# A change to a kernel

A Trainium2 kernel in raw Bass. Each change is traced through the code before it is run; then its result is given, and at the end why.

## The inputs

From the reference program:

~~~python
kernel_name = 'mk_xattn_seq_d1_seqx_r2_59d396'
~~~

The reference program's inputs, by name, type and shape:

~~~text
x: float32 [16, 100, 640]
ctx_768: float32 [16, 722, 384]
L0_xattn_Wq: float32 [640, 640]
L0_xattn_Wk: float32 [384, 640]
L0_xattn_Wv: float32 [384, 640]
L0_xattn_Wq_ca: float32 [4, 640]
L0_xattn_Wk_ca: float32 [384, 640]
L0_xattn_Wv_ca: float32 [384, 640]
L0_xattn_Wout: float32 [640, 640]
L0_xattn_b_out: float32 [640]
~~~

## The kernel

This version passes the check below. Parts that the changes do not touch are left out, as marked.

~~~python
from contextlib import ExitStack
import concourse.bass as bass
from concourse import mybir
F32 = mybir.dt.float32
F32R = mybir.dt.float32r
ALU = mybir.AluOpType
ACT = mybir.ActivationFunctionType
AX = mybir.AxisListType
B, S, H = 16, 100, 640
HEADS = 8
D = H // HEADS
C = 384
T = 4
KEYS = 722 - T
# ... lines 15 to 20 stand in the diff
KT = 6
KP = (KEYS + KT - 1) // KT
KPAD = KT * KP
HALF = KPAD // 2
MT = (R + 127) // 128
RH = R // 2
GT = 4 * S
# ... lines 28 to 31 left out
def raw(ap):
    return ap.bitcast(F32)
def wait_apart(eng, sem, value, passed):
    eng.wait_ge(sem, value)
    eng.sem_inc(passed, 1)
def products(a, b):
    return ((a[0], b[0]), (a[0], b[1]), (a[1], b[0]))
def build(nc, x, xT, encT, encN, caT, asel, Wq, WqT, WkT, Wv, WqcaBD, Wkca, Wvca, Wout, bout, out):
    q_d = nc.dram_tensor("q_split", [2, H, NT], F32R).ap()
    g_d = nc.dram_tensor("g_split", [2, HT, NT], F32R).ap()
    wk_d = nc.dram_tensor("wk_split", [2, H, C], F32R).ap()
# ... lines 43 to 53 stand in the diff
        project_queries(nc, xT, Wq, WqcaBD, q_d, g_d)
        attend(nc, Wv_s, ident, headmask, wbig, x, encT, encN, asel, q_d, g_d, wk_d, wo_d, v2_d, m_d, hs_d)
        project_out(nc, wbig, x, bout, hs_d, out)
def prepare_weights(nc, wbig, Wv_s, ident, headmask, caT, WqT, WkT, Wv, Wkca, Wvca, Wout,
                    wk_d, wo_d, v2_d, m_d):
    with ExitStack() as ctx:
        def sb(name, shape, dt=F32):
            return ctx.enter_context(nc.sbuf_tensor(name, shape, dt))
        def sem(name):
            return ctx.enter_context(nc.semaphore(name))
# ... lines 64 to 89 left out
        v2 = [sb(f"v2_{p}", [B * T, H], F32R) for p in "hl"]
        M = [sb(f"M_{p}", [D, B, HEADS, HT], F32R) for p in "hl"]
        psum = [ctx.enter_context(nc.psum_tensor(f"psw{j}", [128, 512], F32)) for j in range(4)]
        s_raw = [sem(f"s_raw{j}") for j in range(RING)]
        s_hi, s_lo = sem("s_hi"), sem("s_lo")
        s_const = sem("s_const")
# ... lines 96 to 98 left out
        s_st = sem("s_st")
# ... lines 100 to 103 left out
        with nc.Block() as block:
            @block.sync
            def _(sp):
# ... lines 107 to 122 left out
                for p in range(2):
                    sp.dma_start(raw(m_d[p].rearrange("b d n -> d b n")),
                                 raw(M[p][:, :, :, :].rearrange("d b a n -> d b (a n)"))).then_inc(s_st, 16)
                sp.wait_ge(s_st, 16 * STORES)
            @block.gpsimd
            def _(pool):
                nc.gpsimd.memset(ident[:, :], 0.0).then_inc(s_const, 1)
                nc.gpsimd.memset(headmask[:, :], 1.0).then_inc(s_const, 1)
# ... lines 131 to 141 stand in the diff
                return psum[h1 % 4][0:D, :].rearrange("d (h b t) -> d h b t", h=HEADS, b=B)
            @block.scalar
            def _(act):
                def high(k):
                    n = order[k]
                    act.wait_ge(s_raw[k % RING], 16 * (k // RING + 1))
                    nc.scalar.activation(split[n][0], rawview(n), ACT.Copy).then_inc(s_hi, 1)
# ... lines 149 to 165 left out
                def low(k):
                    n = order[k]
                    dve.wait_ge(s_hi, k + 1)
                    nc.vector.tensor_tensor(split[n][1], rawview(n), split[n][0], ALU.subtract).then_inc(s_lo, 1)
# ... lines 170 to 216 left out
def project_queries(nc, xT, Wq, WqcaBD, q_d, g_d):
    with ExitStack() as ctx:
        def sb(name, shape, dt=F32):
            return ctx.enter_context(nc.sbuf_tensor(name, shape, dt))
        def sem(name):
            return ctx.enter_context(nc.semaphore(name))
# ... lines 223 to 231 left out
        ps = [ctx.enter_context(nc.psum_tensor(f"psq{j}", [128, 512], F32)) for j in range(NP)]
        s_w, s_whi, s_wlo, s_xr = sem("s_w"), sem("s_whi"), sem("s_wlo"), sem("s_xr")
        s_xhi, s_xlo, s_q, s_qhi, s_qlo, s_qst = (sem(n) for n in ("s_xhi", "s_xlo", "s_q", "s_qhi", "s_qlo", "s_qst"))
        s_pass = sem("s_pass")
        STORES = 4
        x_view = xT.rearrange("(c p) n -> p c n", p=128)
        with nc.Block() as block:
# ... lines 239 to 243 left out
                def store(g):
                    wait_apart(sp, s_qlo, NP * g + NP, s_pass)
                    for p in range(2):
                        sp.dma_start(raw(q_d[p].rearrange("(c p) n -> p c n", p=128)[:, :, bass.ds(g * GT, GT)]),
                                     raw(qs[p][:, :, :])).then_inc(s_qst, 16)
                        sp.dma_start(raw(g_d[p][:, bass.ds(g * GT, GT)]), raw(gs[p][:, :])).then_inc(s_qst, 16)
# ... lines 250 to 293 left out
            def _(pe):
                pe.wait_ge(s_wlo, 2)
                def group(g, first):
                    for j in range(NP):
# ... lines 298 to 300 left out
                        M = 128 if j < FT else HT
# ... lines 302 to 312 left out
def attend(nc, Wv_s, ident, headmask, wbig, x, encT, encN, asel, q_d, g_d, wk_d, wo_d, v2_d, m_d, hs_d):
    with ExitStack() as ctx:
        def sb(name, shape, dt=F32):
            return ctx.enter_context(nc.sbuf_tensor(name, shape, dt))
        def pair(name, shape):
            return [sb(f"{name}_{p}", shape, F32R) for p in "hl"]
        def sem(name):
            return ctx.enter_context(nc.semaphore(name))
        PRING = 3
# ... lines 322 to 324 left out
        eT, eN = pair("encT", [128, CT, KEYS]), pair("encN", [KP, KT, C])
        qk = pair("qk", [128, CT, R])
        P = [sb(f"probs{j}", [128, KPAD]) for j in range(PRING)]
# ... lines 328 to 345 stand in the diff
        wk = wbig[0:STK, :, 0:HEADS * C].rearrange("p a (h c) -> p a h c", h=HEADS)
        psS = [ctx.enter_context(nc.psum_tensor(f"psS{j}", [128, 2, 512], F32)) for j in range(2)]
        psT = ctx.enter_context(nc.psum_tensor("psT", [128, 2, 512], F32))
# ... lines 349 to 356 stand in the diff
        def tile_in(m):
            return psS[m % 2][0:rows(m), :, 0:HALF]
        def tile_exp(m):
# ... lines 360 to 367 left out
        with nc.Block() as block:
            @block.sync
            def _(sp):
                def load_ahead(b, first=False):
                    def free(name, n):
                        if not first:
                            wait_apart(sp, s[name], n, s["passed_sp"])
                    free("qkp", 6 * b)
                    for p in range(2):
                        q3 = q_d[p].rearrange("(h d) n -> d h n", d=D)[:, :, bass.ds(b * S, S)]
                        sp.dma_start(raw(qst[p][0:D, :, :]), raw(q3)).then_inc(s["qin"], 16)
                        qh = q_d[0].rearrange("(h d) n -> d h n", d=D)[p * EX:(p + 1) * EX, :, bass.ds(b * S, S)]
                        sp.dma_start(raw(qst[p][D:STK, :, :]), raw(qh)).then_inc(s["qin"], 16)
# ... lines 381 to 389 stand in the diff
                    sp.dma_start(xr[:, :], x[bass.ds(b, 1)].rearrange("o p j -> (o p) j")).then_inc(s["xin"], 16)
                    free("b2c", b)
                    for p in range(2):
                        sp.dma_start(raw(Ms[p][:, :, :].rearrange("d a n -> d (a n)")),
                                     raw(m_d[p][bass.ds(b, 1)].rearrange("o d n -> (o d) n"))).then_inc(s["min"], 16)
                    wait_apart(sp, s["encT"], b + 1, s["passed_sp"])
# ... lines 396 to 411 stand in the diff
                    sp.dma_start(raw(wk[D:STK, p]),
                                 raw(wk_d[1].rearrange("(h d) c -> d h c", d=D)[p * EX:(p + 1) * EX]))\
                      .then_inc(s["wkin"], 16)
                load_ahead(0, first=True)
                load_v2(0)
                with sp.Fori(0, B - 1) as i:
                    load_ahead(i + 1)
                    store_hs(i, 0)
                    wait_apart(sp, s["hsp"], 2 * i + 2, s["passed_sp"])
                    load_v2(i + 1)
                    store_hs(i, 1)
                for p in range(2):
# ... lines 424 to 446 stand in the diff
                    nc.gpsimd.tensor_copy(xs[0][:, :], xr[:, :]).then_inc(s["xhi"], 1)
                    pool.wait_ge(s["xhi"], b + 1)
                    nc.gpsimd.tensor_tensor(xs[1][:, :], xr[:, :], xs[0][:, :], ALU.subtract).then_inc(s["xlo"], 1)
                    pool.wait_ge(s["rawT"], 16 * b + 16)
                    if not first:
                        wait_apart(pool, s["scores"], MT * b, s["passed_pool"])
# ... lines 453 to 457 left out
                    if not first:
                        wait_apart(pool, s["u"], 2 * CT * b, s["passed_pool"])
                    nc.gpsimd.tensor_copy(eN[0][:, :, :], rawN[:, :, :]).then_inc(s["encNhi"], 1)
# ... lines 461 to 472 stand in the diff
            @block.tensor
            def _(pe):
                def scores(i, m):
                    n = rows(m)
                    if m == 0:
                        pe.wait_ge(s["qklo"], 6 * i + 6)
# ... lines 479 to 481 left out
                    for half in range(2):
                        k0 = half * (KEYS - HALF)
                        j = 0
                        for c in range(CT):
                            for a, e in products(qk, eT):
                                mm = pe.matmul(psS[m % 2][0:n, half, 0:HALF], a[:, c, m * 128:m * 128 + n],
                                               e[:, c, k0:k0 + HALF], start=(j == 0), stop=(j == 3 * CT - 1))
                                j += 1
                    mm.then_inc(s["scores"], 1)
# ... lines 491 to 497 stand in the diff
                        mm = pe.transpose(psT[0:KP, k // 3, (k % 3) * 128:(k % 3 + 1) * 128],
                                          P[m % PRING][:, k * KP:(k + 1) * KP], ident[:, :])
                    mm.then_inc(s["pt"], 1)
                def context(i, u):
                    half, c = divmod(u, CT)
# ... lines 503 to 508 stand in the diff
                    if u >= 2:
                        pe.wait_ge(s["ulo"], 2 * CT * i + u - 1)
# ... lines 511 to 517 stand in the diff
                def queries(b, j, first=False):
                    half, c = divmod(j, CT)
                    if j == 0:
# ... lines 521 to 527 left out
                    for h in range(4):
                        for p in range(2):
                            mm = pe.matmul(qk_bank(j)[:, h * S:(h + 1) * S],
                                           wk[:, p, 4 * half + h, c * 128:(c + 1) * 128],
                                           qst[p][:, 4 * half + h, :], start=(p == 0), stop=(p == 1))
                    mm.then_inc(s["qkp"], 1)
                def values(i, half):
# ... lines 535 to 541 stand in the diff
                        j = 0
                        for c in range(CT):
# ... lines 544 to 560 stand in the diff
                    for h in range(HEADS):
                        mm = pe.transpose(psB[0:S, h // 4, (h % 4) * S:(h % 4 + 1) * S], P1[:, h, :], ident[0:S, 0:S])
                    mm.then_inc(s["b2t"], 1)
                def b2_values(i):
                    pe.wait_ge(s["p1lo"], i + 1)
                    pe.wait_ge(s["xlo"], i + 1)
                    for h in range(HEADS):
                        for j, (w, a) in enumerate(products(xs, P1T)):
                            mm = pe.matmul(psB[0:D, h // 4, (h % 4) * S:(h % 4 + 1) * S],
                                           w[:, h * D:(h + 1) * D], a[:, h, :], start=(j == 0), stop=(j == 2))
                    mm.then_inc(s["b2pv"], 1)
                def b2_scores2(i):
                    pe.wait_ge(s["hs1lo"], i + 1)
                    pe.wait_ge(s["min"], 32 * i + 32)
                    for h in range(HEADS):
                        for j, (a, w) in enumerate(products([t[:, h // 4, (h % 4) * S:(h % 4 + 1) * S] for t in hs1T],
                                                            [t[:, h, :] for t in Ms])):
                            mm = pe.matmul(psB[0:S, 0, 0:HT], a, w, start=(h == 0 and j == 0),
                                           stop=(h == HEADS - 1 and j == 2))
# ... lines 580 to 586 stand in the diff
                    scores(i, 0)
                    b2_scores(i)
# ... lines 589 to 611 stand in the diff
                    context(i, 3)
# ... lines 613 to 620 stand in the diff
                    queries(0, j, first=True)
                with pe.Fori(0, B - 1) as i:
# ... lines 623 to 625 left out
            def _(act):
                def expo(i, m):
                    n = rows(m)
                    act.wait_ge(s["negmax"], MT * i + m + 1)
                    if m >= PRING:
                        act.wait_ge(s["pt"], MT * i + m - PRING + 1)
                    nc.scalar.activation(P[m % PRING][0:n, 0:KEYS].rearrange("p (a k) -> p a k", a=2), tile_exp(m),
                                         ACT.Exp, bias=negmax[0:n, m:m + 1],
                                         accum_out=total[0:n, m:m + 1]).then_inc(s["exp"], 1)
                def pt_high(i, m):
                    n = rows(m)
                    act.wait_ge(s["pt"], MT * i + m + 1)
                    nc.scalar.activation(
                        PT[0][:, :, m * 128:m * 128 + n].rearrange("p (a k) n -> p a k n", a=2),
                        psT[0:KP, :, 0:384].rearrange("p a (k n) -> p a k n", k=3)[:, :, :, 0:n],
                        ACT.Copy).then_inc(s["pthi"], 1)
                def u_high(i, u):
# ... lines 643 to 658 stand in the diff
                def b2_pt_high(i):
                    act.wait_ge(s["b2t"], i + 1)
                    nc.scalar.activation(P1T[0][:, :, :].rearrange("p (a h) j -> p a (h j)", a=2),
                                         psB[0:S, :, 0:RH], ACT.Copy).then_inc(s["p1hi"], 1)
                def b2_hs_high(i):
                    act.wait_ge(s["b2pv"], i + 1)
                    nc.scalar.activation(hs1T[0], psB[0:D, :, 0:RH], ACT.Copy).then_inc(s["hs1hi"], 1)
                def b2_exp2(i):
                    act.wait_ge(s["c2sub"], i + 1)
# ... lines 668 to 709 stand in the diff
                with act.Fori(0, B - 1) as i:
                    batch(i)
                batch(B - 1, last=True)
            @block.vector
            def _(dve):
                def rowmax(i, m):
                    n = rows(m)
                    dve.wait_ge(s["scores"], MT * i + m + 1)
                    nc.vector.tensor_reduce(negmax[0:n, m:m + 1], tile_in(m), AX.XY, ALU.max,
                                            negate=True).then_inc(s["negmax"], 1)
                def norm(i, m):
# ... lines 721 to 726 left out
                def pt_low(i, m):
                    n = rows(m)
                    dve.wait_ge(s["pthi"], MT * i + m + 1)
                    o = [PT[p][:, :, m * 128:m * 128 + n].rearrange("p (a k) n -> p a k n", a=2) for p in range(2)]
                    nc.vector.tensor_tensor(
                        o[1], psT[0:KP, :, 0:384].rearrange("p a (k n) -> p a k n", k=3)[:, :, :, 0:n], o[0],
# ... lines 733 to 739 stand in the diff
                    cols = slice(half * RH, (half + 1) * RH)
# ... lines 741 to 750 stand in the diff
                    nc.vector.tensor_reduce(st1[:, 0, :].rearrange("p (a h) -> p a h", a=2), v, AX.X, ALU.max,
                                            negate=True).then_inc(s["b2max"], 1)
                    dve.wait_ge(s["b2max"], i + 1)
# ... lines 754 to 757 left out
                def b2_norm(i):
                    dve.wait_ge(s["b2exp"], i + 1)
                    nc.vector.tensor_reduce(st1[:, 1, :], P1[:, :, :], AX.X, ALU.add).then_inc(s["b2sum"], 1)
# ... lines 761 to 767 left out
                def b2_pt_low(i):
                    dve.wait_ge(s["p1hi"], i + 1)
                    o = [P1T[p][:, :, :].rearrange("p (a h) j -> p a (h j)", a=2) for p in range(2)]
                    nc.vector.tensor_tensor(o[1], psB[0:S, :, 0:RH], o[0], ALU.subtract).then_inc(s["p1lo"], 1)
                def b2_hs_low(i):
                    dve.wait_ge(s["hs1hi"], i + 1)
                    nc.vector.tensor_tensor(hs1T[1], psB[0:D, :, 0:RH], hs1T[0], ALU.subtract).then_inc(s["hs1lo"], 1)
                def b2_less_max2(i):
                    dve.wait_ge(s["b2c"], i + 1)
                    v = psB[0:S, 0, 0:HT].rearrange("p (h t) -> p h t", h=HEADS)
                    nc.vector.tensor_reduce(st2[:, 0, :], v, AX.X, ALU.max, negate=True).then_inc(s["c2max"], 1)
                    dve.wait_ge(s["c2max"], i + 1)
                    nc.vector.tensor_tensor(
                        P2[:, :, :], v, st2[:, 0, :].rearrange("p (h o) -> p h o", o=1).to_broadcast([S, HEADS, T]),
                        ALU.add).then_inc(s["c2sub"], 1)
                def b2_norm2(i):
                    dve.wait_ge(s["b2exp2"], i + 1)
                    nc.vector.tensor_reduce(st2[:, 1, :], P2[:, :, :], AX.X, ALU.add).then_inc(s["c2sum"], 1)
                    dve.wait_ge(s["c2sum"], i + 1)
# ... lines 787 to 845 stand in the diff
                    batch(i)
                batch(B - 1, last=True)
def project_out(nc, wbig, x, bout, hs_d, out):
# ... lines 849 to 891 stand in the diff
                        k = 0
                        for c in range(FT):
                            for a, w in products(hsT[j], wo):
                                mm = pe.matmul(ps[j][0:n, half, 0:HW], a[:, c, 0:n], w[:, c, half * HW:(half + 1) * HW],
                                               start=(k == 0), stop=(k == 3 * FT - 1))
                                k += 1
                    mm.then_inc(s_mm, 1)
                tile(0, 0, first=True)
                tile(0, 1, first=True)
                with pe.Fori(1, FULL // 2) as r:
                    tile(r, 0)
                    tile(r, 1)
# ... lines 904 to 935 stand in the diff
    import concourse.bacc as _bacc
    from concourse import mybir as _mybir
    from concourse.bass_utils import run_bass_kernel_spmd as _run
    x = _np.asarray(x)
    ctx = _np.asarray(ctx_768)
    Wq, Wk = _np.asarray(L0_xattn_Wq), _np.asarray(L0_xattn_Wk)
    Wq_ca = _np.asarray(L0_xattn_Wq_ca)
    enc, ca = ctx[:, :KEYS], ctx[:, KEYS:]
    encN = _np.zeros((B, KPAD, C), x.dtype)
    encN[:, :KEYS] = enc
    picked = _np.linspace(0, C - 1, S).astype(_np.int64)
# ... lines 947 to 949 left out
    laid = {
        "x": x,
        "xT": x.reshape(NT, H).T,
# ... lines 953 to 959 stand in the diff
        "Wv": L0_xattn_Wv,
        "WqcaBD": wg,
# ... lines 962 to 976 left out
~~~

## The check

Each version is built for the chip and then run in the instruction-level simulator with its race detector on. The run must end, and the outputs must be finite and agree with the reference within bounds. A version can fail by a data race, a semaphore race, a deadlock, NaN or inf, wrong values, a read of memory that it has not written, or a refusal by the build. The simulator fills memory that was never written with NaN and refuses most reads of bytes that still belong to an earlier tile.

## Change 1, to the kernel above

~~~diff
--- before.py
+++ after.py
@@ -15,6 +15,7 @@
 NT = B * S
 R = HEADS * S
 HT = HEADS * T
+ST = 3 * HT
 SCALE = float(D) ** -0.5
 CT = C // 128
 FT = H // 128
@@ -43,11 +44,11 @@
     wo_d = nc.dram_tensor("wo_split", [2, 128, FT * H], F32R).ap()
     v2_d = nc.dram_tensor("v2_split", [2, B, T, H], F32R).ap()
     m_d = nc.dram_tensor("m_split", [2, B, D, HEADS * HT], F32R).ap()
-    hs_d = nc.dram_tensor("hs_split", [2, H, NT], F32R).ap()
+    hs_d = nc.dram_tensor("hs_all", [H, NT], F32).ap()
     with ExitStack() as keep:
         Wv_s = [keep.enter_context(nc.sbuf_tensor(f"Wv_{p}", [128, CT, H], F32R)) for p in "hl"]
         ident = keep.enter_context(nc.sbuf_tensor("ident", [128, 128], F32))
-        headmask = keep.enter_context(nc.sbuf_tensor("headmask", [HT, HEADS], F32))
+        headmask = keep.enter_context(nc.sbuf_tensor("headmask", [ST, HEADS], F32))
         wbig = keep.enter_context(nc.sbuf_tensor("wbig", [128, 2, FT * H], F32R))
         prepare_weights(nc, wbig, Wv_s, ident, headmask, caT, WqT, WkT, Wv, Wkca, Wvca, Wout,
                         wk_d, wo_d, v2_d, m_d)
@@ -131,11 +132,15 @@
                 pool.wait_ge(s_const, 2)
                 nc.gpsimd.affine_select(out=ident[:, :], in_=ident[:, :], compare_op=ALU.not_equal, fill=1.0,
                                         base=0, pattern=[[-1, 128]], channel_multiplier=1).then_inc(s_const, 1)
-                nc.gpsimd.affine_select(out=headmask[:, :], in_=headmask[:, :], compare_op=ALU.is_ge, fill=0.0,
-                                        base=0, pattern=[[-T, HEADS]], channel_multiplier=1).then_inc(s_const, 1)
-                pool.wait_ge(s_const, 4)
-                nc.gpsimd.affine_select(out=headmask[:, :], in_=headmask[:, :], compare_op=ALU.is_ge, fill=0.0,
-                                        base=T - 1, pattern=[[T, HEADS]], channel_multiplier=-1).then_inc(s_const, 1)
+                done = 3
+                for k in range(3):
+                    block = headmask[k * HT:(k + 1) * HT, :]
+                    for op in (dict(base=0, pattern=[[-T, HEADS]], channel_multiplier=1),
+                               dict(base=T - 1, pattern=[[T, HEADS]], channel_multiplier=-1)):
+                        pool.wait_ge(s_const, done)
+                        nc.gpsimd.affine_select(out=block, in_=block, compare_op=ALU.is_ge, fill=0.0,
+                                                **op).then_inc(s_const, 1)
+                        done += 1
             def m_view(p, h1):
                 return M[p][:, :, h1, :].rearrange("d b (h t) -> d h b t", h=HEADS)
             def ps_m(h1):
@@ -328,18 +333,19 @@
         PT = pair("PT", [KP, KT, R])
         UT = pair("UT", [128, CT, RH])
         qst = pair("qstack", [STK, HEADS, S])
-        hs = pair("hs", [D, 2, RH])
+        hs = sb("hs", [D, 2, RH])
         negmax, total, inv = sb("negmax", [128, MT]), sb("total", [128, MT]), sb("inv", [128, MT])
         xr, xs = sb("x_raw", [S, H]), pair("x", [S, H])
-        ar, As = sb("a_raw", [HT, S]), pair("a", [HT, S])
-        g = pair("g_in", [HT, S])
-        gbd = pair("gbd", [HT, HEADS, S])
-        v2 = pair("v2bd", [HT, H])
+        ar, As = sb("a_raw", [ST, S]), sb("a", [ST, S], F32R)
+        g = sb("g_in", [ST, S], F32R)
+        gbd = sb("gbd", [ST, HEADS, S], F32R)
+        v2 = sb("v2bd", [ST, H], F32R)
         Ms = pair("Min", [D, HEADS, HT])
         P1 = sb("P1", [S, HEADS, S])
         P1T = pair("P1T", [S, HEADS, S])
         P2 = sb("P2", [S, HEADS, T])
-        P2T = pair("P2T", [HT, S])
+        P2x3 = sb("P2x3", [S, 3, HEADS, T])
+        P2T = sb("P2T", [ST, S], F32R)
         st1 = sb("st1", [S, 3, HEADS])
         st2 = sb("st2", [S, 3, HEADS])
         hs1T = [UT[p][0:D, 0:2, :] for p in range(2)]
@@ -349,8 +355,8 @@
         psB = ctx.enter_context(nc.psum_tensor("psB", [128, 2, 512], F32))
         names = """rawT rawN qin gin ain xin v2in min wkin hsout woin
             scores pt u qkp hsp b2s b2t b2pv b2c b2t2
-            exp pthi uhi qkhi hshi b2exp p1hi hs1hi b2exp2 p2hi
-            negmax inv norm ptlo ulo qklo hslo b2max b2sub b2sum b2inv b2norm p1lo hs1lo
+            exp pthi uhi qkhi b2exp p1hi hs1hi b2exp2 p2hi
+            negmax inv norm ptlo ulo qklo hs b2max b2sub b2sum b2inv b2norm p1lo hs1lo
             c2max c2sub c2sum c2inv c2norm p2lo ready passed_sp passed_pool
             encThi encT encNhi encN gbd ahi a xhi xlo v2bd""".split()
         s = {n: sem("s_" + n) for n in names}
@@ -381,9 +387,10 @@
                     free("encN", b)
                     sp.dma_start(rawT[:, :, :], encT[bass.ds(b, 1)].rearrange("o (c p) k -> p (o c) k", p=128))\
                       .then_inc(s["rawT"], 16)
-                    free("gbd", 2 * b)
-                    for p in range(2):
-                        sp.dma_start(raw(g[p][:, :]), raw(g_d[p][:, bass.ds(b * S, S)])).then_inc(s["gin"], 16)
+                    free("gbd", b)
+                    for k, p in enumerate((0, 1, 0)):
+                        sp.dma_start(raw(g[k * HT:(k + 1) * HT, :]), raw(g_d[p][:, bass.ds(b * S, S)]))\
+                          .then_inc(s["gin"], 16)
                     free("a", b)
                     sp.dma_start(ar[:, :], asel[bass.ds(b, 1)].rearrange("o p j -> (o p) j")).then_inc(s["ain"], 16)
                     free("xlo", b)
@@ -396,16 +403,13 @@
                     sp.dma_start(rawN[:, :, :], encN[bass.ds(b, 1)].rearrange("o (k p) c -> p (o k) c", p=KP))\
                       .then_inc(s["rawN"], 16)
                 def load_v2(b):
-                    for p in range(2):
-                        src = v2_d[p][bass.ds(b, 1)].rearrange("o t n -> (o t) n")
-                        for h in range(HEADS):
-                            sp.dma_start(raw(v2[p][h * T:(h + 1) * T, :]), raw(src)).then_inc(s["v2in"], 16)
+                    for k, p in enumerate((0, 0, 1)):
+                        src = v2_d[p][bass.ds(b, 1)].to_broadcast([HEADS, T, H])
+                        sp.dma_start(raw(v2[k * HT:(k + 1) * HT, :]), raw(src)).then_inc(s["v2in"], 16)
                 def store_hs(b, half):
-                    wait_apart(sp, s["hslo"], 2 * b + half + 2, s["passed_sp"])
-                    for p in range(2):
-                        dst = hs_d[p].rearrange("(a h d) n -> a d h n", a=2, d=D)[half][:, :, bass.ds(b * S, S)]
-                        sp.dma_start(raw(dst), raw(hs[p][:, half, :].rearrange("d (h n) -> d h n", h=4)))\
-                          .then_inc(s["hsout"], 16)
+                    wait_apart(sp, s["hs"], 2 * b + half + 2, s["passed_sp"])
+                    dst = hs_d.rearrange("(a h d) n -> a d h n", a=2, d=D)[half][:, :, bass.ds(b * S, S)]
+                    sp.dma_start(dst, hs[:, half, :].rearrange("d (h n) -> d h n", h=4)).then_inc(s["hsout"], 16)
                 for p in range(2):
                     sp.dma_start(raw(wk[0:D, p]), raw(wk_d[0].rearrange("(h d) c -> d h c", d=D)))\
                       .then_inc(s["wkin"], 16)
@@ -424,23 +428,23 @@
                     sp.dma_start(raw(wbig[:, p, :]), raw(wo_d[p])).then_inc(s["woin"], 16)
                 store_hs(B - 1, 0)
                 store_hs(B - 1, 1)
-                sp.wait_ge(s["hsout"], 1 + 16 * 4 * B)
+                sp.wait_ge(s["hsout"], 1 + 16 * 2 * B)
                 sp.wait_ge(s["woin"], 32)
             @block.gpsimd
             def _(pool):
                 def split_inputs(b, first=False):
-                    pool.wait_ge(s["gin"], 32 * b + 32)
+                    pool.wait_ge(s["gin"], 48 * b + 48)
                     if not first:
                         pool.wait_ge(s["b2s"], b)
-                    for p in range(2):
-                        nc.gpsimd.tensor_tensor(
-                            gbd[p][:, :, :], g[p][:, :].rearrange("p (o j) -> p o j", o=1).to_broadcast([HT, HEADS, S]),
-                            headmask[:, :].rearrange("p (h o) -> p h o", o=1).to_broadcast([HT, HEADS, S]),
-                            ALU.mult).then_inc(s["gbd"], 1)
+                    nc.gpsimd.tensor_tensor(
+                        gbd[:, :, :], g[:, :].rearrange("p (o j) -> p o j", o=1).to_broadcast([ST, HEADS, S]),
+                        headmask[:, :].rearrange("p (h o) -> p h o", o=1).to_broadcast([ST, HEADS, S]),
+                        ALU.mult).then_inc(s["gbd"], 1)
                     wait_apart(pool, s["ain"], 16 * b + 16, s["passed_pool"])
-                    nc.gpsimd.tensor_copy(As[0][:, :], ar[:, :]).then_inc(s["ahi"], 1)
+                    nc.gpsimd.tensor_copy(As[:, :], ar[:, :]).then_inc(s["ahi"], 1)
                     pool.wait_ge(s["ahi"], b + 1)
-                    nc.gpsimd.tensor_tensor(As[1][:, :], ar[:, :], As[0][:, :], ALU.subtract).then_inc(s["a"], 1)
+                    low = slice(2 * HT, ST)
+                    nc.gpsimd.tensor_tensor(As[low, :], ar[low, :], As[low, :], ALU.subtract).then_inc(s["a"], 1)
                     pool.wait_ge(s["xin"], 16 * b + 16)
                     if not first:
                         wait_apart(pool, s["b2pv"], b, s["passed_pool"])
@@ -461,12 +465,11 @@
                     pool.wait_ge(s["encNhi"], b + 1)
                     nc.gpsimd.tensor_tensor(eN[1][:, :, :], rawN[:, :, :], eN[0][:, :, :], ALU.subtract)\
                       .then_inc(s["encN"], 1)
-                    pool.wait_ge(s["v2in"], 16 * 2 * HEADS * (b + 1))
-                    for p in range(2):
-                        v = v2[p][:, :].rearrange("p (h d) -> p h d", h=HEADS)
-                        nc.gpsimd.tensor_tensor(
-                            v, v, headmask[:, :].rearrange("p (h o) -> p h o", o=1).to_broadcast([HT, HEADS, D]),
-                            ALU.mult).then_inc(s["v2bd"], 1)
+                    pool.wait_ge(s["v2in"], 48 * b + 48)
+                    v = v2[:, :].rearrange("p (h d) -> p h d", h=HEADS)
+                    nc.gpsimd.tensor_tensor(
+                        v, v, headmask[:, :].rearrange("p (h o) -> p h o", o=1).to_broadcast([ST, HEADS, D]),
+                        ALU.mult).then_inc(s["v2bd"], 1)
                 split_inputs(0, first=True)
                 with pool.Fori(1, B) as b:
                     split_inputs(b)
@@ -491,7 +494,7 @@
                 def turn(i, m):
                     pe.wait_ge(s["norm"], MT * i + m + 1)
                     if m == 0:
-                        pe.wait_ge(s["hslo"], 2 * i + 1)
+                        pe.wait_ge(s["hs"], 2 * i + 1)
                     else:
                         pe.wait_ge(s["ptlo"], MT * i + m)
                     for k in range(KT):
@@ -503,6 +506,7 @@
                     if u == 0:
                         pe.wait_ge(s["encN"], i + 1)
                         pe.wait_ge(s["ptlo"], MT * i + (RH + 127) // 128)
+                    if u == 1:
                         pe.wait_ge(s["p2lo"], i + 1)
                     if u == CT:
                         pe.wait_ge(s["ptlo"], MT * i + MT)
@@ -511,7 +515,7 @@
                     j = 0
                     for k in range(KT):
                         for e, a in products(eN, PT):
-                            mm = pe.matmul(psB[:, u % 2, 0:RH], e[:, k, c * 128:(c + 1) * 128],
+                            mm = pe.matmul(psB[:, (u + 1) % 2, 0:RH], e[:, k, c * 128:(c + 1) * 128],
                                            a[:, k, half * RH:(half + 1) * RH], start=(j == 0), stop=(j == 3 * KT - 1))
                             j += 1
                     mm.then_inc(s["u"], 1)
@@ -535,7 +539,7 @@
                     pe.wait_ge(s["ulo"], 2 * CT * i + CT * (half + 1))
                     if half == 0:
                         pe.wait_ge(s["ptlo"], MT * i + MT)
-                        pe.wait_ge(s["v2bd"], 2 * i + 2)
+                        pe.wait_ge(s["v2bd"], i + 1)
                     for h in range(4):
                         hh = slice((4 * half + h) * D, (4 * half + h + 1) * D)
                         o = psT[0:D, half, h * S:(h + 1) * S]
@@ -544,17 +548,15 @@
                             for w, a in products(Wv_s, UT):
                                 pe.matmul(o, w[:, c, hh], a[:, c, h * S:(h + 1) * S], start=(j == 0), stop=False)
                                 j += 1
-                        for j, (w, a) in enumerate(products(v2, P2T)):
-                            mm = pe.matmul(o, w[:, hh], a[:, :], start=False, stop=(j == 2))
+                        mm = pe.matmul(o, v2[:, hh], P2T[:, :], start=False, stop=True)
                     mm.then_inc(s["hsp"], 1)
                 def b2_scores(i):
-                    pe.wait_ge(s["gbd"], 2 * i + 2)
+                    pe.wait_ge(s["gbd"], i + 1)
                     pe.wait_ge(s["a"], i + 1)
                     for half in range(2):
-                        for j, (a, e) in enumerate(products(As, gbd)):
-                            mm = pe.matmul(psB[0:S, half, 0:RH], a[:, :],
-                                           e[:, 4 * half:4 * half + 4, :].rearrange("p h j -> p (h j)"),
-                                           start=(j == 0), stop=(j == 2))
+                        mm = pe.matmul(psB[0:S, half, 0:RH], As[:, :],
+                                       gbd[:, 4 * half:4 * half + 4, :].rearrange("p h j -> p (h j)"),
+                                       start=True, stop=True)
                     mm.then_inc(s["b2s"], 1)
                 def b2_turn(i):
                     pe.wait_ge(s["b2norm"], i + 1)
@@ -580,7 +582,7 @@
                     mm.then_inc(s["b2c"], 1)
                 def b2_turn2(i):
                     pe.wait_ge(s["c2norm"], i + 1)
-                    pe.transpose(psB[0:HT, 0, 0:S], P2[:, :, :].rearrange("p h t -> p (h t)"),
+                    pe.transpose(psB[0:ST, 0, 0:S], P2x3[:, :, :, :].rearrange("p k h t -> p (k h t)"),
                                  ident[0:S, 0:S]).then_inc(s["b2t2"], 1)
                 def batch(i, last=False):
                     ahead = (lambda j: None) if last else (lambda j: queries(i + 1, j))
@@ -589,23 +591,23 @@
                     scores(i, 1)
                     scores(i, 2)
                     turn(i, 0)
-                    b2_turn(i)
                     scores(i, 3)
                     turn(i, 1)
-                    b2_values(i)
+                    b2_turn(i)
                     scores(i, 4)
                     turn(i, 2)
-                    b2_scores2(i)
+                    b2_values(i)
                     scores(i, 5)
                     turn(i, 3)
+                    b2_scores2(i)
                     scores(i, 6)
                     turn(i, 4)
+                    context(i, 0)
                     b2_turn2(i)
                     turn(i, 5)
-                    context(i, 0)
-                    turn(i, 6)
                     ahead(0)
                     context(i, 1)
+                    turn(i, 6)
                     ahead(1)
                     context(i, 2)
                     ahead(2)
@@ -613,8 +615,8 @@
                     values(i, 0)
                     ahead(3)
                     context(i, 4)
+                    context(i, 5)
                     ahead(4)
-                    context(i, 5)
                     ahead(5)
                     values(i, 1)
                 for j in range(2 * CT):
@@ -643,16 +645,16 @@
                     act.wait_ge(s["u"], 2 * CT * i + u + 1)
                     if u == CT:
                         act.wait_ge(s["hsp"], 2 * i + 1)
-                    nc.scalar.activation(UT[0][:, u % CT, :], psB[:, u % 2, 0:RH], ACT.Copy).then_inc(s["uhi"], 1)
+                    nc.scalar.activation(UT[0][:, u % CT, :], psB[:, (u + 1) % 2, 0:RH], ACT.Copy).then_inc(s["uhi"], 1)
                 def qk_high(b, j):
                     half, c = divmod(j, CT)
                     act.wait_ge(s["qkp"], 6 * b + j + 1)
                     nc.scalar.activation(qk[0][:, c, half * RH:(half + 1) * RH], qk_bank(j),
                                          ACT.Copy).then_inc(s["qkhi"], 1)
-                def hs_high(i, half):
+                def hs_out(i, half):
                     act.wait_ge(s["hsp"], 2 * i + half + 1)
-                    act.wait_ge(s["hsout"], 64 * i + 1)
-                    nc.scalar.activation(hs[0][:, half, :], psT[0:D, half, 0:RH], ACT.Copy).then_inc(s["hshi"], 1)
+                    act.wait_ge(s["hsout"], 32 * i + 1)
+                    nc.scalar.activation(hs[:, half, :], psT[0:D, half, 0:RH], ACT.Copy).then_inc(s["hs"], 1)
                 def b2_exp(i):
                     act.wait_ge(s["b2sub"], i + 1)
                     nc.scalar.activation(P1[:, :, :], P1[:, :, :], ACT.Exp).then_inc(s["b2exp"], 1)
@@ -668,42 +670,42 @@
                     nc.scalar.activation(P2[:, :, :], P2[:, :, :], ACT.Exp).then_inc(s["b2exp2"], 1)
                 def b2_pt2_high(i):
                     act.wait_ge(s["b2t2"], i + 1)
-                    nc.scalar.activation(P2T[0][:, :], psB[0:HT, 0, 0:S], ACT.Copy).then_inc(s["p2hi"], 1)
+                    nc.scalar.activation(P2T[:, :], psB[0:ST, 0, 0:S], ACT.Copy).then_inc(s["p2hi"], 1)
                 def batch(i, last=False):
                     ahead = (lambda j: None) if last else (lambda j: qk_high(i + 1, j))
                     expo(i, 0)
                     expo(i, 1)
                     b2_exp(i)
+                    pt_high(i, 0)
                     expo(i, 2)
-                    pt_high(i, 0)
+                    pt_high(i, 1)
+                    expo(i, 3)
                     b2_pt_high(i)
-                    expo(i, 3)
-                    pt_high(i, 1)
+                    pt_high(i, 2)
+                    expo(i, 4)
                     b2_hs_high(i)
-                    expo(i, 4)
-                    pt_high(i, 2)
+                    pt_high(i, 3)
+                    expo(i, 5)
                     b2_exp2(i)
-                    expo(i, 5)
-                    pt_high(i, 3)
+                    pt_high(i, 4)
                     expo(i, 6)
-                    pt_high(i, 4)
+                    u_high(i, 0)
                     b2_pt2_high(i)
                     pt_high(i, 5)
-                    u_high(i, 0)
-                    pt_high(i, 6)
                     ahead(0)
                     u_high(i, 1)
+                    pt_high(i, 6)
                     ahead(1)
                     u_high(i, 2)
                     ahead(2)
                     u_high(i, 3)
-                    hs_high(i, 0)
+                    hs_out(i, 0)
                     ahead(3)
                     u_high(i, 4)
+                    u_high(i, 5)
                     ahead(4)
-                    u_high(i, 5)
                     ahead(5)
-                    hs_high(i, 1)
+                    hs_out(i, 1)
                 nc.scalar.activation(st2[:, 2, :], ident[0:S, 0:HEADS], ACT.Copy).then_inc(s["hsout"], 1)
                 for j in range(2 * CT):
                     qk_high(0, j)
@@ -733,7 +735,7 @@
                         ALU.subtract).then_inc(s["ptlo"], 1)
                 def u_low(i, u):
                     dve.wait_ge(s["uhi"], 2 * CT * i + u + 1)
-                    nc.vector.tensor_tensor(UT[1][:, u % CT, :], psB[:, u % 2, 0:RH], UT[0][:, u % CT, :],
+                    nc.vector.tensor_tensor(UT[1][:, u % CT, :], psB[:, (u + 1) % 2, 0:RH], UT[0][:, u % CT, :],
                                             ALU.subtract).then_inc(s["ulo"], 1)
                 def qk_low(b, j):
                     half, c = divmod(j, CT)
@@ -741,10 +743,6 @@
                     dve.wait_ge(s["qkhi"], 6 * b + j + 1)
                     nc.vector.tensor_tensor(qk[1][:, c, cols], qk_bank(j), qk[0][:, c, cols],
                                             ALU.subtract).then_inc(s["qklo"], 1)
-                def hs_low(i, half):
-                    dve.wait_ge(s["hshi"], 2 * i + half + 1)
-                    nc.vector.tensor_tensor(hs[1][:, half, :], psT[0:D, half, 0:RH], hs[0][:, half, :],
-                                            ALU.subtract).then_inc(s["hslo"], 1)
                 def b2_less_max(i):
                     dve.wait_ge(s["b2s"], i + 1)
                     v = heads4(psB[0:S, :, 0:RH])
@@ -787,59 +785,58 @@
                     nc.vector.reciprocal(st2[:, 2, :], st2[:, 1, :]).then_inc(s["c2inv"], 1)
                     dve.wait_ge(s["c2inv"], i + 1)
                     nc.vector.tensor_tensor(
-                        P2[:, :, :], P2[:, :, :],
-                        st2[:, 2, :].rearrange("p (h o) -> p h o", o=1).to_broadcast([S, HEADS, T]),
+                        P2x3[:, :, :, :], P2[:, :, :].rearrange("p (o h) t -> p o h t", o=1).to_broadcast([S, 3, HEADS, T]),
+                        st2[:, 2, :].rearrange("p (o h u) -> p o h u", o=1, u=1).to_broadcast([S, 3, HEADS, T]),
                         ALU.mult).then_inc(s["c2norm"], 1)
                 def b2_pt2_low(i):
                     dve.wait_ge(s["p2hi"], i + 1)
-                    nc.vector.tensor_tensor(P2T[1][:, :], psB[0:HT, 0, 0:S], P2T[0][:, :],
+                    low = slice(HT, 2 * HT)
+                    nc.vector.tensor_tensor(P2T[low, :], psB[low, 0, 0:S], P2T[low, :],
                                             ALU.subtract).then_inc(s["p2lo"], 1)
                 def batch(i, last=False):
                     ahead = (lambda j: None) if last else (lambda j: qk_low(i + 1, j))
                     rowmax(i, 0)
                     norm(i, 0)
+                    rowmax(i, 1)
                     b2_less_max(i)
-                    rowmax(i, 1)
                     norm(i, 1)
-                    b2_norm(i)
                     rowmax(i, 2)
                     pt_low(i, 0)
                     norm(i, 2)
-                    b2_pt_low(i)
+                    b2_norm(i)
                     rowmax(i, 3)
                     pt_low(i, 1)
                     norm(i, 3)
-                    b2_hs_low(i)
+                    b2_pt_low(i)
                     rowmax(i, 4)
                     pt_low(i, 2)
                     norm(i, 4)
-                    b2_less_max2(i)
+                    b2_hs_low(i)
                     rowmax(i, 5)
                     pt_low(i, 3)
                     norm(i, 5)
-                    b2_norm2(i)
+                    b2_less_max2(i)
                     rowmax(i, 6)
                     pt_low(i, 4)
                     norm(i, 6)
+                    b2_norm2(i)
+                    u_low(i, 0)
                     b2_pt2_low(i)
                     pt_low(i, 5)
-                    u_low(i, 0)
-                    pt_low(i, 6)
                     ahead(0)
                     u_low(i, 1)
+                    pt_low(i, 6)
                     ahead(1)
                     u_low(i, 2)
                     ahead(2)
                     u_low(i, 3)
-                    hs_low(i, 0)
                     ahead(3)
                     u_low(i, 4)
+                    u_low(i, 5)
                     ahead(4)
-                    u_low(i, 5)
                     ahead(5)
-                    hs_low(i, 1)
                 for j in range(PRING):
-                    nc.vector.memset(P[j][:, KEYS:KPAD], 0.0).then_inc(s["hslo" if j == 0 else "ready"], 1)
+                    nc.vector.memset(P[j][:, KEYS:KPAD], 0.0).then_inc(s["hs" if j == 0 else "ready"], 1)
                 for j in range(2 * CT):
                     qk_low(0, j)
                 with dve.Fori(0, B - 1) as i:
@@ -849,43 +846,69 @@
     with ExitStack() as ctx:
         def sb(name, shape, dt=F32):
             return ctx.enter_context(nc.sbuf_tensor(name, shape, dt))
+        def sem(name):
+            return ctx.enter_context(nc.semaphore(name))
         FULL, REST = divmod(NT, 128)
         HW = H // 2
         wo = [wbig[:, p, :].rearrange("p (c n) -> p c n", c=FT) for p in range(2)]
+        hsr = [sb(f"hsT_raw{j}", [128, FT, 128]) for j in range(2)]
         hsT = [[sb(f"hsT{j}_{p}", [128, FT, 128], F32R) for p in "hl"] for j in range(2)]
         xin = [sb(f"x_in{j}", [128, H]) for j in range(2)]
         res = [sb(f"res{j}", [128, H]) for j in range(2)]
         bias = sb("bias", [128, H])
         ps = [ctx.enter_context(nc.psum_tensor(f"pso{j}", [128, 2, 512], F32)) for j in range(2)]
-        s_b = ctx.enter_context(nc.semaphore("s_bias"))
-        s_pass = ctx.enter_context(nc.semaphore("s_passed_out"))
-        s_in = [ctx.enter_context(nc.semaphore(f"s_in{j}")) for j in range(2)]
-        s_mm, s_sum, s_res = (ctx.enter_context(nc.semaphore(n)) for n in ("s_mm", "s_sum", "s_res"))
-        s_st = [ctx.enter_context(nc.semaphore(f"s_store{j}")) for j in range(2)]
+        s_b, s_hi, s_lo, s_mm, s_sum, s_res, s_pass = (
+            sem(n) for n in ("s_bias", "s_hs_hi", "s_hs_lo", "s_mm", "s_sum", "s_res", "s_passed_out"))
+        s_in, s_x, s_st = ([sem(f"{n}{j}") for j in range(2)] for n in ("s_in", "s_x_in", "s_store"))
         x2, out2 = x.rearrange("b s n -> (b s) n"), out.rearrange("b s n -> (b s) n")
         with nc.Block() as block:
             @block.sync
             def _(sp):
                 def load(r, j, n=128):
-                    t0 = (2 * r + j) * 128
-                    for p in range(2):
-                        sp.dma_start(raw(hsT[j][p][:, :, 0:n]),
-                                     raw(hs_d[p].rearrange("(c p) n -> p c n", p=128)[:, :, bass.ds(t0, n)]))\
-                          .then_inc(s_in[j], 16)
-                    sp.dma_start(xin[j][0:n, :], x2[bass.ds(t0, n), :]).then_inc(s_in[j], 16)
+                    sp.dma_start(hsr[j][:, :, 0:n],
+                                 hs_d.rearrange("(c p) n -> p c n", p=128)[:, :, bass.ds((2 * r + j) * 128, n)])\
+                      .then_inc(s_in[j], 16)
                 load(0, 0)
+                load(0, 1)
                 sp.dma_start(bias[:, :], bout.rearrange("(o n) -> o n", o=1).to_broadcast([128, H])).then_inc(s_b, 16)
-                load(0, 1)
                 with sp.Fori(1, FULL // 2) as r:
                     for j in range(2):
-                        wait_apart(sp, s_res, 2 * r + j - 1, s_pass)
+                        wait_apart(sp, s_lo, 2 * r + j - 1, s_pass)
                         load(r, j)
-                sp.wait_ge(s_res, FULL - 1)
+                sp.wait_ge(s_lo, FULL - 1)
                 load(FULL // 2, 0, REST)
+            @block.scalar
+            def _(act):
+                def load_x(r, j, n=128):
+                    act.dma_start(xin[j][0:n, :], x2[bass.ds((2 * r + j) * 128, n), :]).then_inc(s_x[j], 16)
+                def high(r, j, n=128, first=False):
+                    act.wait_ge(s_in[j], 16 * r + 16)
+                    if not first:
+                        act.wait_ge(s_mm, 2 * r + j - 1)
+                    nc.scalar.activation(hsT[j][0][:, :, 0:n], hsr[j][:, :, 0:n], ACT.Copy).then_inc(s_hi, 1)
+                def store(r, j, n=128):
+                    act.wait_ge(s_res, 2 * r + j + 1)
+                    act.dma_start(out2[bass.ds((2 * r + j) * 128, n), :], res[j][0:n, :]).then_inc(s_st[j], 16)
+                load_x(0, 0)
+                load_x(0, 1)
+                high(0, 0, first=True)
+                high(0, 1, first=True)
+                with act.Fori(0, FULL // 2 - 1) as r:
+                    for j in range(2):
+                        store(r, j)
+                        load_x(r + 1, j)
+                        high(r + 1, j)
+                store(FULL // 2 - 1, 0)
+                load_x(FULL // 2, 0, REST)
+                high(FULL // 2, 0, REST)
+                store(FULL // 2 - 1, 1)
+                store(FULL // 2, 0, REST)
+                act.wait_ge(s_st[0], 16 * (FULL // 2 + 1))
+                act.wait_ge(s_st[1], 16 * (FULL // 2))
             @block.tensor
             def _(pe):
                 def tile(r, j, n=128, first=False):
-                    pe.wait_ge(s_in[j], 48 * r + 48)
+                    pe.wait_ge(s_lo, 2 * r + j + 1)
                     if not first:
                         pe.wait_ge(s_sum, 2 * r + j - 1)
                     for half in range(2):
@@ -904,32 +927,34 @@
                 tile(FULL // 2, 0, REST)
             @block.vector
             def _(dve):
-                def tile(r, j, n=128, first=False):
+                def low(r, j, n=128):
+                    dve.wait_ge(s_hi, 2 * r + j + 1)
+                    nc.vector.tensor_tensor(hsT[j][1][:, :, 0:n], hsr[j][:, :, 0:n], hsT[j][0][:, :, 0:n],
+                                            ALU.subtract).then_inc(s_lo, 1)
+                def finish(r, j, n=128, first=False):
                     dve.wait_ge(s_mm, 2 * r + j + 1)
                     if not first:
                         dve.wait_ge(s_st[j], 16 * r)
                     v = [t[0:n, :].rearrange("p (a k) -> p a k", a=2) for t in (res[j], bias, xin[j])]
                     nc.vector.tensor_tensor(v[0], ps[j][0:n, :, 0:HW], v[1], ALU.add).then_inc(s_sum, 1)
                     dve.wait_ge(s_sum, 2 * r + j + 1)
+                    dve.wait_ge(s_x[j], 16 * r + 16)
                     nc.vector.tensor_tensor(v[0], v[0], v[2], ALU.add).then_inc(s_res, 1)
+                low(0, 0)
+                low(0, 1)
                 dve.wait_ge(s_b, 16)
-                tile(0, 0, first=True)
-                tile(0, 1, first=True)
-                with dve.Fori(1, FULL // 2) as r:
-                    tile(r, 0)
-                    tile(r, 1)
-                tile(FULL // 2, 0, REST)
-            @block.scalar
-            def _(act):
-                def store(r, j, n=128):
-                    act.wait_ge(s_res, 2 * r + j + 1)
-                    act.dma_start(out2[bass.ds((2 * r + j) * 128, n), :], res[j][0:n, :]).then_inc(s_st[j], 16)
-                with act.Fori(0, FULL // 2) as r:
-                    store(r, 0)
-                    store(r, 1)
-                store(FULL // 2, 0, REST)
-                act.wait_ge(s_st[0], 16 * (FULL // 2 + 1))
-                act.wait_ge(s_st[1], 16 * (FULL // 2))
+                finish(0, 0, first=True)
+                low(1, 0)
+                finish(0, 1, first=True)
+                low(1, 1)
+                with dve.Fori(1, FULL // 2 - 1) as r:
+                    for j in range(2):
+                        finish(r, j)
+                        low(r + 1, j)
+                finish(FULL // 2 - 1, 0)
+                low(FULL // 2, 0, REST)
+                finish(FULL // 2 - 1, 1)
+                finish(FULL // 2, 0, REST)
 def kernel(x, ctx_768, L0_xattn_Wq, L0_xattn_Wk, L0_xattn_Wv, L0_xattn_Wq_ca, L0_xattn_Wk_ca, L0_xattn_Wv_ca,
            L0_xattn_Wout, L0_xattn_b_out):
     import numpy as _np
@@ -953,7 +978,7 @@
         "encT": enc.transpose(0, 2, 1),
         "encN": encN,
         "caT": ca.reshape(B * T, C).T,
-        "asel": _np.tile(ca[:, :, picked], (1, HEADS, 1)),
+        "asel": _np.tile(ca[:, :, picked], (1, 3 * HEADS, 1)),
         "Wq": Wq,
         "WqT": Wq.T,
         "WkT": Wk.T,
~~~

### Trace

1. Hunks in order.
- Constants: `ST = 3 * HT` = 96, with HT = 32.
- build: `hs_d` becomes one F32 tensor; `headmask` grows to [96, 8].
- prepare_weights: six `affine_select` calls on 32-partition blocks, counted on `s_const`.
- attend buffers: `hs` single F32; `As`, `g`, `gbd`, `v2`, `P2T` stacked on 96 partitions; new `P2x3`.
- Semaphores: `hshi` and `hslo` replaced by `hs`.
- SP: three `g` loads, three broadcast `v2` loads, one `hs` store per half; new `gin`, `v2in`, `hsout` counts.
- Pool: one `gbd` op, in-place low of `As`, one `v2bd` op.
- PE: `turn` waits on `hs`; the `p2lo` wait moves from u==0 to u==1; context bank is `(u + 1) % 2`; single stacked matmuls; new order.
- ACT and DVE: bank flip, `hs_out`, `hs_low` removed, new orders.
- project_out: raw load, split on ACT and DVE, new `s_hi`, `s_lo`, `s_x`.
- Host: `asel` tiled 24 times.

2. Numbers. R = 800, MT = 7, RH = 400, CT = 3, NT = 1600, FULL = 12, REST = 64.

3. Stacked arithmetic. `As` blocks are (hi, hi, lo) and `g` is loaded `(0, 1, 0)`, giving hi·hi, hi·lo, lo·hi. `v2` is `(0, 0, 1)` and `P2T` has `low = slice(HT, 2 * HT)`, so (hi, lo, hi): again the three products. `asel` gives 4·24 = 96 rows. `P2x3` is written whole by `b2_norm2` before the `c2norm` wait of `b2_turn2`.

4. Headmask. Two memsets and the `ident` select bring `s_const` to 3. Waits 3 to 8 each follow one increment, so the chain is serial. Whether the channel index counts from the block's first partition, the Trainium skill does not say. If it counted absolutely, blocks 1 and 2 would be zero and the values wrong; this stays open. Any other waiters on `s_const` would be in lines left out.

5. Broadcast load. `v2_d[p][bass.ds(b, 1)]` is [1, T, H], broadcast to [8, 4, 640], into 32 rows of 640. The element counts match, and row h·4+t receives t as before. The Trainium skill, "DMA: Bandwidth & Descriptors", allows a source to repeat. `v2in` gains 48 per batch, matching `48 * b + 48`. `load_v2(i + 1)` follows `hsp >= 2i+2`, which follows `v2bd >= i+1`, so batches do not mix on the counter.

6. SP and Pool counts. `free("gbd", b)` matches one `gbd` increment per batch. The overwrite of `As` and `gbd` follows `b2s >= b`. `hsout` ends at 1 + 16·32 = 513, equal to `1 + 16 * 2 * B`. `hs` starts at 1 from the memset; `hs_out(i, half)` makes it 2i+half+2, the value `store_hs` needs. `hs_out` waits for `32 * i + 1`: i=0 needs 1, i=1 needs 33, i=15 needs 481. No store of batch i is issued before `hs_out(i, 0)`, so 32i+1 means all earlier stores landed. For half 1 the value was already passed at half 0.

7. `turn(i, 0)` needs `hs >= 2i+1`, which is `hs_out(i-1, 1)`, the last reader of psT bank 1; `hs_out(i-1, 0)` precedes it on ACT. The removed `hs_low` takes only the `hshi` wait with it.

8. Deadlock in the new orders? Walk of one batch.
- scores 0, b2_scores, scores 1; DVE rowmax 0, norm 0 (expo 0), rowmax 1, b2_less_max; ACT expo 1, b2_exp; DVE norm 1.
- The waits of `scores` at lines 479 to 481 are left out. If scores m needs exp m-2, then scores 2 needs expo 0. ACT pt_high 0 needs turn 0, which follows scores 2 and needs norm 0. Then expo 2, pt_low 0, norm 2, b2_norm.
- scores 3 (expo 1), turn 1 (ptlo 1), pt_high 1, rowmax 3, expo 3, pt_low 1, norm 3, b2_turn, b2_pt_high, b2_pt_low.
- The same pattern runs for m = 4, 5, 6 with b2_values, b2_scores2 and b2_exp2. scores 6 needs expo 4 only; b2_less_max2 follows norm 5, then b2_exp2, pt_high 4, rowmax 6, expo 6, pt_low 4, norm 6, b2_norm2.
- context 0 needs `ptlo >= 7i+4` (pt_low 3), then u_high 0, b2_turn2, u_low 0, b2_pt2_high, b2_pt2_low, turn 5, pt 5, ahead 0, context 1, turn 6 (ptlo 7i+6). No cycle appears.

9. psB bank 1 at `context(i, 0)`, now without the `p2lo` wait. The last earlier readers of bank 1 are b2_hs_high and b2_hs_low. `b2_scores2` waits on `hs1lo >= i+1` earlier on PE, so both are complete. Meanwhile b2_less_max2 and b2_turn2 use bank 0 only. The Trainium skill, "PSUM — Partial Sum Buffer", treats different banks as free of collision.

10. psB bank 0. `b2_turn2` writes after `c2norm`, which follows the `c2sub` read. `context(i, 1)` writes bank 0 after `p2lo >= i+1`. For u ≥ 2, `ulo >= 6i+u-1` frees the same-parity bank. The next `b2_scores(i+1)` follows `values(i, 1)`, which waits for `ulo >= 6i+6`.

11. UT aliasing with `hs1T` = `UT[p][0:D, 0:2, :]`. `u_high(i, 0)` overwrites it after `u`, posted by context 0. The PSUM page states that matmuls complete in program order, so b2_scores2 has finished reading. On ACT it also follows b2_exp2, chained through `c2sub` and `b2c`. u_high 4 and 5 follow u_high 3 and its `hsp` wait. `values(i, 0)` reads `P2T` after the `p2lo` wait of context 1.

12. Queries ahead. `qk_bank` and the waits of `queries` are left out. `ahead(0)` still follows scores 6 and turn 5. If the bank is in psS, ACT now runs expo 6 earlier relative to it. qk_high(i+1, 0) overwrites `qk` after `qkp`, which follows scores 6 on PE. `turn(i, 6)` reads `P[0]` after norm 6. The next expo(i+1, 0) follows pt_high 6 on ACT, which waited on `pt`.

13. project_out, tile t = 2r+j.
- The SP load of t ≥ 2 waits for `s_lo >= t-1`, the low of t-2, which followed its high. The last load (t=12) waits for 11.
- `high` waits for `16r+16` and `s_mm >= t-1`, so PE has finished `hsT[j]`; `low` inherits this through `s_hi`.
- `load_x(r+1, j)` follows the `s_res >= t+1` wait in `store`, so `xin[j]` has been read.
- `finish` waits for `s_st[j] >= 16r` and `s_x[j] >= 16r+16`.
- The loops give highs 0 to 12 in order and DVE lows 0 to 12; `s_st` ends at 112 and 96.
- Cycle test: finish 0, low 2 (store 0, high 2), finish 1, low 3; at the tail, finish 10, low 12, finish 11, finish 12, with ACT store 10, high 12, store 11. All of these can be met.

14. Legality. The in-place subtracts start both SBUF inputs at partition 64 on Pool; on DVE one input is PSUM, and both start at 32. The transpose output of 96×100 fits one bank. SBUF use shrinks or grows little. The DVE operands of `P2x3` have three free dimensions.

15. Weighing. No printed line leaves an access unordered, a count mismatched or a cycle. The open items are the channel base in step 4 and the unseen `queries` waits. The riskiest new access is context 0 writing psB bank 1, closed by `pe.wait_ge(s["hs1lo"], i + 1)` in `b2_scores2`. The version should pass.

Verdict before the run: it passes the check (chance of passing: 66 in 100).

### Result

The version failed with a data race.

~~~text
RaceCondition: Serialization hazard (Pool instruction with Q7 core 0 reading SBUF partitions 64-79 then Pool instruction with Q7 core 4 reading SBUF partitions 64-79): the earlier instruction is Pool instruction #18 and engine Pool is only synchronized with Pool instructions through #17 when the current instruction issues; two Q7 cores both reading, or both writing, the same 16 SBUF partitions at the same time can corrupt data and hang the Pool engine (seen on trn2 hardware). Make the Pool engine wait for the earlier instruction's completion before it issues the current one.
Earlier instruction:
I-1065 :  PL TensorTensor wait:S[s_ahi]>=1 out=[dt.float32r@a_set+6400:[[100, 32], [1, 100]]] in=[dt.float32@a_raw_set+6400:[[100, 32], [1, 100]], dt.float32r@a_set+6400:[[100, 32], [1, 100]]] op=AluOpType.subtract  update:S[s_a]++1
Current instruction:
I-1067 :  PL TensorCopy wait:S[s_xin]>=16 out=[dt.float32r@x_h_set:[[640, 100], [1, 640]]] in=[dt.float32@x_raw_set:[[640, 100], [1, 640]]]  update:S[s_xhi]++1
~~~

## Trying a fix

The message sets Pool instruction #18, the in-place low subtract of `As` (I-1065), against the following `tensor_copy` into `xs[0]` (I-1067). The change restricts the subtract to `low = slice(2 * HT, ST)`, partitions 64 to 95. Pool cores count from an operand's start partition, so core 0 reads 64-79 there. The copy starts at partition 0 and spans 100, so its core 4 reads 64-79 as well. Pool is synchronized only through #17; the `ahi` wait precedes the subtract and `xin` says nothing of it. Before the change both started at 0. A repair can make Pool wait for the subtract before its next compute. A wait on `s["a"]` right behind it does so in every batch. The `headmask` selects, the other shifted Pool operands, are already chained on `s_const`.

~~~diff
--- before.py
+++ after.py
@@ -446,4 +446,5 @@
                     low = slice(2 * HT, ST)
                     nc.gpsimd.tensor_tensor(As[low, :], ar[low, :], As[low, :], ALU.subtract).then_inc(s["a"], 1)
+                    pool.wait_ge(s["a"], b + 1)
                     pool.wait_ge(s["xin"], 16 * b + 16)
                     if not first:
~~~

Each batch adds one to `a`, so `b + 1` is reached exactly by the subtract just issued, and later increments come from Pool after the wait. The remaining printed Pool operands in `attend` start at partition 0, so no other core pair is shifted. No cycle arises, since the subtract depends only on work already awaited. The risk is a second fault further on, in the new psB order, the left-out `queries` waits or `project_out`, which the early stop hid. Chance of passing: 77 in 100.

The patched version passed the check.

The patched version passed, so the message's race is gone and the other changed parts hold in the simulator; it was not run on a chip. The patch cures the fault: Pool now holds every later instruction until the subtract has completed. It gives up only the overlap of that subtract with the `xs[0]` copy. All of change 1 stays, and the printed code shows no other place to mend.

## Why change 1 failed

The deciding rule comes from the message: two Q7 cores must not read, or write, the same 16 partitions at once, even in different tensors. The Trainium skill, "GPSIMD Engine Reference", agrees that consecutive Pool instructions are no barrier between cores. In the kernel before the change the two neighbours had no wait either; their common start partition gave each group of 16 partitions a single core.

The trace in hindsight. Step 14 reached the line and stopped at legality: "The in-place subtracts start both SBUF inputs at partition 64 on Pool". It took equal start partitions as enough and never looked at the next Pool instruction. Step 6 checked only the overwrite of `As` against `b2s`.

The printed code showed the gap. The subtract increments `s["a"]`, and in the failing version only PE and SP wait on it. The `b2pv >= b` wait before the copy on later trips concerns the previous batch. Step 4 saw the same offset pattern in `headmask`, where each select is serialized by `s_const`, and did not carry the question over.

Step 15, "No printed line leaves an access unordered", is false by the message's rule. Step 12 also errs, without bearing on this failure: "ACT now runs expo 6 earlier relative to it" is the wrong way round. On ACT five calls stood between `expo(i, 6)` and `ahead(0)` before the change, and three stand there now. The counts recheck: 513, 481, 112, 96. The `headmask` selects left open in step 4 stand unchanged in the patched version, whose values agreed with the reference in the simulator.

To carry over. When a change gives a GpSimd operand a new start partition, or brings Pool instructions with different starts next to each other, check whether two cores read, or write, the same 16 partitions, even in unrelated tensors. If so, look for a Pool wait between them that shows the earlier instruction complete, on its own semaphore or on one that follows from it.
